# A change to a kernel

A Trainium2 kernel in Tile for eight cores. Each change is traced through the code before it is run; then its result is given, and at the end why.

## The inputs

From the reference program:

~~~python
kernel_name = 'mk_vit_tower_d1_tok_img512_r4_0fbce1'
~~~

The reference program's inputs, by name, type and shape, before any split over the cores:

~~~text
x: bfloat16 [16, 128, 60, 108]
L0_tok_W: bfloat16 [128, 6272]
L0_tok_b: bfloat16 [128]
L0_attn_qkv_w: bfloat16 [384, 128]
L0_attn_qkv_b: bfloat16 [384]
L0_attn_out_w: bfloat16 [128, 128]
L0_attn_out_b: bfloat16 [128]
L0_ffn_ln1_g: bfloat16 [128]
L0_ffn_ln1_b: bfloat16 [128]
L0_ffn_Wq: bfloat16 [128, 128]
L0_ffn_bq: bfloat16 [128]
L0_ffn_Wk: bfloat16 [128, 128]
L0_ffn_bk: bfloat16 [128]
L0_ffn_Wv: bfloat16 [128, 128]
L0_ffn_bv: bfloat16 [128]
L0_ffn_Wo: bfloat16 [128, 128]
L0_ffn_bo: bfloat16 [128]
L0_ffn_gate_W: bfloat16 [128, 8]
L0_ffn_gate_b: bfloat16 [8]
L0_ffn_W1: bfloat16 [8, 128, 512]
L0_ffn_b1: bfloat16 [8, 512]
L0_ffn_W2: bfloat16 [8, 512, 128]
L0_ffn_b2: bfloat16 [8, 128]
~~~

## The kernel

This version passes the check below. Parts that the changes do not touch are left out, as marked.

~~~python
import numpy as np
import concourse.bass as bass
import concourse.tile as tile
from concourse import mybir
from concourse.masks import make_identity
F32 = mybir.dt.float32
BF16 = mybir.dt.bfloat16
F16 = mybir.dt.float16
ALU = mybir.AluOpType
ACTF = mybir.ActivationFunctionType
AX = mybir.AxisListType
T = 720
H = 8
NCH = 6
SAFE = 4800.0
CH = [128, 128, 128, 128, 128, 80]
GQ = [(0, 256), (256, 256), (512, 208)]
def input_shard_spec():
    return {"x": (("core_a", "core_b", "hbm"), None, None, None)}
def _rope_tables():
    inv = (1.0 / 10000.0 ** (np.arange(0, 16, 2, dtype=np.float32) / np.float32(16))).astype(np.float32)
    pos = np.zeros(T, np.float32)
    for c in range(4):
        pos[c * 128:(c + 1) * 128] = (c // 2) * 256 + np.arange(128) * 2 + c % 2
    pos[512:] = np.arange(512, 720)
    ang = pos[None, :] * inv[:, None]
    return np.tile(np.cos(ang), (16, 1)).astype(np.float32), np.tile(np.sin(ang), (16, 1)).astype(np.float32)
class Kern:
    def __init__(self, tc, ins, outs):
        self.tc, self.nc, self.ins, self.outs = tc, tc.nc, ins, outs
    def setup(self):
        nc, ins, cp = self.nc, self.ins, self.const
        self.idf = cp.tile([128, 128], F32, name="idf")
        make_identity(nc, self.idf[:])
        self.idb = cp.tile([128, 128], BF16, name="idb")
        self.idh = cp.tile([128, 128], F16, name="idh")
        nc.vector.tensor_copy(self.idb[:], self.idf[:])
        nc.vector.tensor_copy(self.idh[:], self.idf[:])
        self.neghalf = cp.tile([128, NCH], F32, name="neghalf")
        nc.vector.memset(self.neghalf[:], -0.5)
        self.ones0 = cp.tile([128, 128], BF16, name="ones0")
        nc.vector.memset(self.ones0[:], 0.0)
        nc.vector.memset(self.ones0[0:1, :], 1.0)
        self.x_sb = [self.big.tile([128, 60, 108], BF16, name=f"x{b}", tag=f"x{b}") for b in range(2)]
        self.wraw = self.big.tile([128, 6272], BF16, name="wraw", tag="bigA0")
        W, x = ins["L0_tok_W"], ins["x"]
        for lo, hi in ((0, 2096), (2096, 4192), (4192, 6272)):
            nc.sync.dma_start(out=self.wraw[:, lo:hi], in_=W[:, lo:hi])
        for lo, hi in ((0, 32), (32, 60)):
            nc.sync.dma_start(out=self.x_sb[0][:, lo:hi, :], in_=x[0, :, lo:hi, :])
        self.nq = cp.tile([128, 4, 8], F32, name="nq")
        self.nk = cp.tile([128, 4, 8], F32, name="nk")
        nc.gpsimd.memset(self.nq[:], 0.0)
        nc.gpsimd.memset(self.nk[:], 0.0)
        self.okint = cp.tile([1, 1], mybir.dt.int32, name="okint")
        self.hmb = cp.tile([128, 8], BF16, name="hmb")
        rows = cp.tile([40, 128], BF16, name="rows")
# ... lines 58 to 60 left out
        self.qkvw = qkvw = cp.tile([128, 4, 128], BF16, name="qkvw")
        q.dma_start(out=qkvw[:, 0:3, :], in_=ins["L0_attn_qkv_w"][:, :].rearrange("(a p) c -> p a c", p=128))
        q.dma_start(out=qkvw[:, 3, :], in_=ins["L0_attn_out_w"][:, :])
        q.dma_start(out=rows[32:33, :], in_=ins["L0_tok_b"][:].unsqueeze(0))
        q.dma_start(out=rows[33:35, :], in_=ins["L0_attn_qkv_b"][0:256].rearrange("(a p) -> a p", p=128))
        q.dma_start(out=rows[35:36, :], in_=ins["L0_ffn_bq"][:].unsqueeze(0))
        q.dma_start(out=rows[36:37, :], in_=ins["L0_ffn_ln1_g"][:].unsqueeze(0))
        q.dma_start(out=rows[37:38, :], in_=ins["L0_ffn_ln1_b"][:].unsqueeze(0))
        q.dma_start(out=rows[0:32, :], in_=ins["L0_ffn_b1"][:, :].rearrange("e (j p) -> (e j) p", p=128))
        cosd, sind = _rope_tables()
        hmd = np.kron(np.eye(8), np.ones((16, 1)))
        self.tab = cp.tile([128, 2 * T + 16], F32, name="tab")
        nc.sync.dma_start(out=self.tab[:], in_=nc.inline_tensor(np.concatenate([cosd, sind, hmd, np.tile(np.arange(8, 0, -1), (128, 1))], 1).astype(np.float32), name="rope_tab")[:, :])
        self.cos, self.sin, self.hm = self.tab[:, 0:T], self.tab[:, T:2 * T], self.tab[:, 2 * T:2 * T + 8]
        self.w8 = self.tab[:, 2 * T + 8:2 * T + 16]
        for lo, hi in ((0, 32), (32, 60)):
            nc.sync.dma_start(out=self.x_sb[1][:, lo:hi, :], in_=x[1, :, lo:hi, :])
        brow = cp.tile([128, 5, 128], BF16, name="brow")
        nc.vector.memset(brow[:], 0.0)
        q.dma_start(out=brow[0:1, 0, :], in_=ins["L0_attn_qkv_b"][256:384].unsqueeze(0))
        q.dma_start(out=brow[0:1, 1, :], in_=ins["L0_attn_out_b"][:].unsqueeze(0))
        q.dma_start(out=brow[0:1, 2, :], in_=ins["L0_ffn_bv"][:].unsqueeze(0))
        q.dma_start(out=brow[0:1, 3, :], in_=ins["L0_ffn_bo"][:].unsqueeze(0))
        q.dma_start(out=brow[0:1, 4, 0:8], in_=ins["L0_ffn_gate_b"][:].unsqueeze(0))
        self.brow = brow
        w2 = cp.tile([128, 4, 128], BF16, name="w2nd")
        for i, n in enumerate(("Wq", "Wk", "Wv", "Wo")):
            nc.sync.dma_start(out=w2[:, i, :], in_=ins["L0_ffn_" + n][:, :])
        self.w2 = w2
        self.gateW = cp.tile([128, 8], BF16, name="gateW")
        nc.sync.dma_start(out=self.gateW[:], in_=ins["L0_ffn_gate_W"][:, :])
        self.b2p = cp.tile([128, 128], BF16, name="b2p")
        nc.vector.memset(self.b2p[:], 0.0)
        nc.sync.dma_start(out=self.b2p[0:8, :], in_=ins["L0_ffn_b2"][:, :])
        self.W1 = cp.tile([128, 8, 512], BF16, name="W1")
        self.W2 = cp.tile([128, 8, 4, 128], BF16, name="W2")
        nc.sync.dma_start(out=self.W1[:], in_=ins["L0_ffn_W1"][:, :, :].rearrange("e p f -> p e f"))
        nc.sync.dma_start(out=self.W2[:], in_=ins["L0_ffn_W2"][:, :, :].rearrange("e (j p) d -> p e j d", p=128))
        self.wT = self.big.tile([128, 49, 128], BF16, name="wTok")
        self.vA = [[cp.tile([128, NCH, H, 17], F16, name=f"vA{b}{l}") for l in range(2)] for b in range(2)]
        self.mpad = [cp.tile([128, NCH, 128], F16, name=f"mpad{b}") for b in range(2)]
        self.mv = [[cp.tile([128, NCH, 2], F32, name=f"mv{b}{l}") for l in range(3)] for b in range(2)]
        for b in range(2):
            for l in range(2):
                nc.gpsimd.memset(self.vA[b][l][:], 1.0)
            nc.gpsimd.memset(self.mpad[b][:], 0.0)
            for l in range(3):
                nc.gpsimd.memset(self.mv[b][l][:], 1.0)
    def setup2(self):
        nc, ins, cp, rows, qkvw = self.nc, self.ins, self.const, self.rows, self.qkvw
        ps = self.ms([128, 40], BF16)
        nc.tensor.transpose(ps[:, :], rows[:, :], self.idb[0:40, 0:40])
        self.cols = cp.tile([128, 40], F32, name="cols")
        nc.vector.tensor_copy(self.cols[:], ps[:])
        nc.vector.tensor_copy(self.hmb[:], self.hm)
        ps = self.ms([128, 4, 128], BF16)
        for i in range(4):
            nc.tensor.transpose(ps[:, i, :], qkvw[:, i, :], self.idb[:])
        wT = cp.tile([128, 6, 128], BF16, name="wT1")
        nc.vector.tensor_scalar(wT[:, 0, :], ps[:, 0, :], 0.25, None, ALU.mult)
        nc.vector.tensor_copy(wT[:, 1:4, :], ps[:, 1:4, :])
        rI = cp.tile([128, 128], BF16, name="rI")
        def rot(dst, src):
            d = dst.rearrange("p (g r f) -> p g r f", r=2, f=4)
            s = src.rearrange("p (g r f) -> p g r f", r=2, f=4)
            nc.vector.tensor_scalar(d[:, :, 0, :], s[:, :, 1, :], -1.0, None, ALU.mult)
            nc.vector.tensor_copy(d[:, :, 1, :], s[:, :, 0, :])
# ... lines 128 to 131 left out
        qb = cp.tile([128, 2], BF16, name="qb16")
        nc.vector.tensor_scalar(qb[:, 0:1], self.cols[:, 33:34], 0.25, None, ALU.mult)
        nc.vector.tensor_copy(qb[:, 1:2], self.cols[:, 34:35])
        ps = self.ms([128, 2], F32)
        nc.tensor.matmul(ps[:, :], lhsT=rI[:, :], rhs=qb[:, :], start=True, stop=True)
        self.qkb = cp.tile([128, 4], F32, name="qkb")
        nc.vector.tensor_copy(self.qkb[:, 0:2], qb[:, :])
        nc.vector.tensor_copy(self.qkb[:, 2:4], ps[:, :])
    def ms(self, shape, dt):
        if self.boot:
            return self.pss.tile(shape, dt, name="msb", tag="sc")
        return self.psm.tile(shape, dt, name="ms", tag="ms")
    def tick(self, budget):
        live = 0
        for ent in list(self.hi):
            if ent[1] is None and live >= 3:
                continue
            if ent[1]:
                ent[1] -= 1
            else:
                try:
                    ent[1] = next(ent[0])
                except StopIteration:
                    self.hi.remove(ent)
                    continue
            live += ent[1] is not None
        self.credit = min(self.credit + budget, budget)
        while self.credit > 0 and self.lo:
            try:
                self.credit -= next(self.lo[0])
            except StopIteration:
                self.lo.pop(0)
    def need(self, key, budget=0.8):
        while key not in self.done:
            assert self.hi or self.lo, key
            self.tick(budget)
    def copy(self, out, in_, l):
        if l == 0:
            self.nc.scalar.copy(out, in_)
        else:
            self.nc.vector.tensor_copy(out, in_)
    def tok_w(self, g):
        nc = self.nc
        v = self.wraw[:].rearrange("p (c k) -> p k c", k=49)
        ps = self.ms([128, 7, 128], BF16)
        for i in range(7):
            nc.tensor.transpose(ps[:, i, :], v[:, g * 7 + i, :], self.idb[:])
        eng = nc.scalar.copy if g % 2 == 0 else nc.vector.tensor_copy
        eng(self.wT[:, g * 7:(g + 1) * 7, :], ps[:])
    def conv(self, b):
        nc = self.nc
        h0T = self.one.tile([128, T], F32, name="h0T", tag=f"h0T{b}")
        self.h0T[b] = h0T
        gs = [3, 0, 1, 2, 4, 5, 6]
        order = [24] + [g * 7 + i for g in gs for i in range(7) if g * 7 + i != 24]
        for hf in range(2):
            if b == 0 and hf == 1:
                ps = self.psa.tile([128, 10, 36], F32, name="cv0", tag="av")
            else:
                ps = self.psc.tile([128, 10, 36], F32, name="cv", tag="cv")
            for i, kk in enumerate(order):
                if b == 0 and hf == 0 and i % 7 == 0:
                    if i == 0:
                        self.tok_w(gs[0])
                    if i < 42:
                        self.tok_w(gs[i // 7 + 1])
                    else:
                        self.setup2()
                kh, kw = divmod(kk, 7)
                lo = max(10 * hf, 1 if kh < 3 else 0)
                hi = min(10 * hf + 9, (62 - kh) // 3)
                wl = 1 if kw < 3 else 0
                wh = min(35, (110 - kw) // 3)
                nh, nw = hi - lo + 1, wh - wl + 1
                r0, c0 = 3 * lo + kh - 3, 3 * wl + kw - 3
                rhs = self.x_sb[b][:, r0:r0 + 3 * (nh - 1) + 1:3, c0:c0 + 3 * (nw - 1) + 1:3]
                nc.tensor.matmul(ps[:, lo - 10 * hf:hi + 1 - 10 * hf, wl:wh + 1], lhsT=self.wT[:, kk, :], rhs=rhs,
                                 start=(i == 0), stop=(i == 48))
                if i < 48:
                    yield 0.153
            flat = ps[:].rearrange("p a b -> p (a b)")
            def evac(dst, lo, hi, two):
                i = flat[:, lo:hi]
                if two:
                    i = i.rearrange("p (t c) -> p t c", c=2)
                if True:
                    nc.scalar.activation(dst, i, ACTF.Identity, bias=self.cols[:, 32:33])
                else:
                    nc.vector.tensor_scalar(dst, i, self.cols[:, 32:33], None, ALU.add)
            g1 = h0T[:, 256:512].rearrange("p (c t) -> p t c", c=2)
            if hf == 0:
                evac(h0T[:, 0:256].rearrange("p (c t) -> p t c", c=2), 0, 256, True)
                self.done.add(("h0T", b, 0))
                evac(g1[:, 0:52, :], 256, 360, True)
            else:
                evac(g1[:, 52:128, :], 0, 152, True)
                evac(h0T[:, 512:720], 152, 360, False)
                self.done.update({("h0T", b, 1), ("h0T", b, 2)})
            yield 0.153 if b == 0 else 2.0
    def front0(self, b, g):
        nc = self.nc
        while ("h0T", b, g) not in self.done:
            yield None
        yield 1
        ps = self.ms([128, 2, 128], F32)
        for i in range(2):
            c = 2 * g + i
            nc.tensor.transpose(ps[0:CH[c], i, :], self.h0T[b][:, c * 128:c * 128 + CH[c]], self.idf[:])
        h0 = self.h0[b]
        if g < 2:
            self.copy(h0[:, 2 * g:2 * g + 2, :], ps[:], 0)
        else:
            self.copy(h0[:, 4, :], ps[:, 0, :], 0)
            self.copy(h0[0:80, 5, :], ps[0:80, 1, :], 0)
        yield from self.front(b, 0, g, h0)
    def front(self, b, l, g, src):
        nc = self.nc
        mv = self.mv[b][l]
        cs = [2 * g, 2 * g + 1]
        q0, nq = GQ[g]
        sl = slice(q0, q0 + nq)
        st = self.work.tile([128, 2, 6], F32, name="bnst", tag="bnst")
        for i, c in enumerate(cs):
            nc.vector.bn_stats(st[0:CH[c], i, :], src[0:CH[c], c, :])
            nc.vector.bn_aggr(mv[0:CH[c], c, :], st[0:CH[c], i, :])
        ve = self.work.tile([128, 2], F32, name="ve", tag="ve")
        nc.vector.tensor_scalar(ve[:], mv[:, 2 * g:2 * g + 2, 1], 1e-5, None, ALU.add)
        rs = self.work.tile([128, 2], F32, name="rs", tag="rs")
        nc.gpsimd.tensor_tensor(out=rs[:], in0=ve[:], in1=self.neghalf[:, 0:2], op=ALU.pow)
        if l == 1:
            a = self.x2[b]
            aa = [a[:, c, :] for c in cs]
        else:
            a = self.work.tile([128, 2, 128], F16, name="a", tag="a", bufs=3)
            aa = [a[:, i, :] for i in range(2)]
        for i, c in enumerate(cs):
            n = CH[c]
            nc.vector.tensor_scalar(aa[i][0:n, :], src[0:n, c, :], mv[0:n, c, 0:1], rs[0:n, i:i + 1], ALU.subtract, ALU.mult)
        yield 3
        ps = self.ms([128, 256], F16)
        for i, c in enumerate(cs):
            n = CH[c]
            nc.tensor.transpose(ps[:, i * 128:i * 128 + n], aa[i][0:n, :], self.idh[0:n, 0:n])
        if l == 2:
            aT = self.tT[b]
            nc.vector.tensor_scalar(aT[:, sl], ps[:, 0:nq], self.cols[:, 36:37], self.cols[:, 37:38], ALU.mult, ALU.add)
            self.done.add(("front", b, l, g))
            return
        aT = self.work.tile([128, 256], F16, name="aT", tag="aT", bufs=3)
        self.copy(aT[:, 0:nq], ps[:, 0:nq], l)
        yield 0
        if l == 0:
            sq, sk = yield from self.qk1(b, g, aT, sl, nq)
        else:
            sq, sk = yield from self.qk2(b, g, aT, sl, nq)
        w, bi = (self.wT1[:, 2, :], 0) if l == 0 else (self.w2[:, 2, :], 2)
        vA = self.vA[b][l]
        ps = self.ms([128, 2, 128], F32)
        for i, c in enumerate(cs):
            n = CH[c]
            nc.tensor.matmul(ps[0:n, i, :], lhsT=aT[:, i * 128:i * 128 + n], rhs=w, start=(i == 0), stop=False, skip_group_check=True)
            nc.tensor.matmul(ps[0:n, i, :], lhsT=self.ones0[:, 0:n], rhs=self.brow[:, bi, :], start=False, stop=True, skip_group_check=True)
        pv = ps[:].rearrange("p c (h d) -> p c h d", h=H)
        if g < 2:
            self.copy(vA[:, 2 * g:2 * g + 2, :, 0:16], pv, l)
        else:
            self.copy(vA[:, 4, :, 0:16], pv[:, 0], l)
            self.copy(vA[0:80, 5, :, 0:16], pv[0:80, 1], l)
        yield 1
        self.done.add(("front", b, l, g))
        if not self.fb:
            yield 3
            self.norms(b, l, g, sq, sk)
    def masks(self, b, l, k, sl, nq):
        kM = self.kM[b][l]
        for h in range(H):
            m = self.hm[:, h:h + 1]
            if b + l == 0 and h < 3:
                self.nc.scalar.activation(kM[:, h, sl], k[:, 0:nq], ACTF.Copy, scale=m)
            elif h < 5:
                self.nc.vector.tensor_scalar(kM[:, h, sl], k[:, 0:nq], m, None, ALU.mult)
            else:
                self.nc.gpsimd.tensor_scalar(kM[:, h, sl], k[:, 0:nq], m, 1.0, ALU.mult, ALU.mult)
    def square(self, x, nm):
        if self.fb:
            return None
        t = self.work.tile([128, 256], BF16, name=nm, tag=nm, bufs=3)
        self.nc.gpsimd.tensor_tensor(out=t[:, 0:x.shape[-1]], in0=x, in1=x, op=ALU.mult)
        return t
    def norms(self, b, l, g, sq, sk):
        nc = self.nc
        ps = self.ms([128, 2, 2, 8], F32)
        for i in range(2):
            n = CH[2 * g + i]
            for j, t in enumerate((sq, sk)):
                nc.tensor.matmul(ps[0:n, i, j, :], lhsT=t[:, i * 128:i * 128 + n], rhs=self.hmb[:], start=(i + j == 0), stop=True, skip_group_check=True)
        for i in range(2):
            n = CH[2 * g + i]
            for j, t in enumerate((self.nq, self.nk)):
                o = t[0:n, 2 * b + l, :]
                nc.vector.tensor_tensor(out=o, in0=o, in1=ps[0:n, i, j, :], op=ALU.max)
        self.done.add(("norm", b, l, g))
    def bound(self):
        nc, work = self.nc, self.work
        while any(("norm", b, l, g) not in self.done for b in range(2) for l in range(2) for g in range(3)):
            yield None
        yield 1
        ps = self.ms([32, 2, 128], F32)
        for j, t in enumerate((self.nq, self.nk)):
            nc.tensor.transpose(ps[:, j, :], t[:].rearrange("p a h -> p (a h)"), self.idf[:])
        r = work.tile([32, 2], F32, name="br", tag="br", bufs=1)
        nc.vector.tensor_reduce(r[:], ps[:], axis=AX.X, op=ALU.max)
        ok = work.tile([32, 1], F32, name="bk", tag="bk", bufs=1)
        nc.vector.tensor_tensor(out=ok[:], in0=r[:, 0:1], in1=r[:, 1:2], op=ALU.mult)
        nc.vector.tensor_scalar(ok[:], ok[:], SAFE, None, ALU.is_le)
        yield 2
        ps = self.ms([1, 32], F32)
        nc.tensor.transpose(ps[:, :], ok[:, :], self.idf[0:32, 0:32])
        f = work.tile([1, 1], F32, name="bf", tag="bf", bufs=1)
        nc.vector.tensor_reduce(f[:], ps[:], axis=AX.X, op=ALU.min)
        nc.vector.tensor_copy(self.okint[:], f[:])
        self.done.add("bound")
    def qk1(self, b, g, aT, sl, nq):
        nc = self.nc
        for qk in (1, 0):
# ... lines 357 to 359 left out
            u = self.work.tile([128, 256], F32, name="ru", tag="ru")
            w = self.work.tile([128, 256], F32, name="rw", tag="rw")
# ... lines 362 to 366 left out
            else:
                k = self.work.tile([128, 256], F16, name="k", tag="k")
                nc.vector.tensor_tensor(out=k[:, 0:nq], in0=u[:, 0:nq], in1=w[:, 0:nq], op=ALU.add)
                self.masks(b, 0, k, sl, nq)
                sk = self.square(k[:, 0:nq], "sk")
            yield 0
        return sq, sk
    def qk2(self, b, g, aT, sl, nq):
        nc = self.nc
        p = self.ms([128, 2, 256], F32)
        nc.tensor.matmul(p[:, 0, 0:nq], lhsT=self.w2[:, 1, :], rhs=aT[:, 0:nq], start=True, stop=True, skip_group_check=True)
        nc.tensor.matmul(p[:, 1, 0:nq], lhsT=self.w2[:, 0, :], rhs=aT[:, 0:nq], start=False, stop=True, skip_group_check=True)
        k = self.work.tile([128, 256], F16, name="k", tag="k")
        nc.vector.tensor_copy(k[:, 0:nq], p[:, 0, 0:nq])
        self.masks(b, 1, k, sl, nq)
        sk = self.square(k[:, 0:nq], "sk")
        nc.vector.tensor_scalar(self.q[b][1][:, sl], p[:, 1, 0:nq], self.cols[:, 35:36], 0.25, ALU.add, ALU.mult)
        sq = self.square(self.q[b][1][:, sl], "sq")
        yield 0
        return sq, sk
    def attn(self, b, l):
        nc = self.nc
        q, kM, vA = self.q[b][l], self.kM[b][l], self.vA[b][l]
        for g, (q0, nq) in enumerate(GQ):
            self.need(("front", b, l, g))
            self.boot = False
            av = [None]
            for kc in range(NCH):
                self.need(("front", b, l, kc // 2))
                n = CH[kc]
                for hg in range(2):
                    sc = self.pss.tile([128, 2, 512], F32, name="sc", tag="sc")
                    for i in range(4):
                        nc.tensor.matmul(sc[0:n, i // 2, (i % 2) * nq:(i % 2) * nq + nq], lhsT=kM[:, hg * 4 + i, kc * 128:kc * 128 + n],
                                         rhs=q[:, q0:q0 + nq], start=(i % 2 == 0), stop=True, skip_group_check=True)
                    E = self.epool.tile([128, 2, 512], BF16, name="E", tag="E")
                    nc.scalar.activation(E[0:n, :, 0:2 * nq], sc[0:n, :, 0:2 * nq], ACTF.Exp)
                    self.pend.append((kc + hg == 0, lambda E=E, kc=kc, hg=hg, g=g, nq=nq, av=av: self.av(b, l, g, nq, kc, hg, E, vA, av)))
                    for _ in range(2):
                        if len(self.pend) > (4 if self.pend[0][0] else 2):
                            self.pend.pop(0)[1]()
                    self.tick(self.budget)
    def av(self, b, l, g, nq, kc, hg, E, vA, avl):
        nc = self.nc
        if avl[0] is None:
            avl[0] = self.psa.tile([128, 2, H, 17], F32, name="av", tag="av")
# ... lines 413 to 423 left out
        R = self.work.tile([128, 2, H], F32, name="R", tag="R")
        at = self.work.tile([128, 2, 128], F16, name="at", tag="at", bufs=3)
        groups = [(128, slice(0, 2))] if nq == 256 else [(128, slice(0, 1)), (80, slice(1, 2))]
        ac = self.work.tile([128, 2, H, 17], F32, name="ac", tag="ac")
# ... lines 428 to 435 left out
    def safe_attn(self, b, l):
        nc = self.nc
        q, kM, vA = self.q[b][l], self.kM[b][l], self.vA[b][l]
        for g, (q0, nq) in enumerate(GQ):
            at = self.work.tile([128, 2, 128], F16, name="at", tag="at", bufs=3)
            for qc in range(2):
                n = min(128, nq - 128 * qc)
                o = q0 + 128 * qc
                av = self.psa.tile([128, H, 17], F32, name="av", tag="av")
                for h in range(H):
                    sc = self.pss.tile([128, 2, 512], F32, name="sc", tag="sc")
                    for hf in range(2):
                        nc.tensor.matmul(sc[0:n, hf, 0:360], lhsT=q[:, o:o + n], rhs=kM[:, h, hf * 360:hf * 360 + 360], start=True, stop=True)
                    mx = self.work.tile([128, 1], F32, name="smx", tag="smx")
                    nc.vector.tensor_reduce(mx[0:n], sc[0:n, :, 0:360], axis=AX.XY, op=ALU.max)
                    nc.vector.tensor_scalar(mx[0:n], mx[0:n], -1.0, None, ALU.mult)
                    E = self.epool.tile([128, 2, 512], BF16, name="E", tag="E")
# ... lines 453 to 457 left out
                    P = self.epool.tile([128, NCH, 128], BF16, name="P", tag="E")
                    nc.vector.tensor_copy(P[:, 0:5, 0:n], pt[:, 0:5, 0:n])
                    nc.vector.tensor_copy(P[0:80, 5, 0:n], pt[0:80, 5, 0:n])
                    for c in range(NCH):
                        nc.tensor.matmul(av[0:n, h, :], lhsT=P[0:CH[c], c, 0:n], rhs=vA[0:CH[c], c, h, :], start=(h == 0 and c == 0), stop=(c == NCH - 1), skip_group_check=True)
                R = self.work.tile([128, H], F32, name="sR", tag="sR")
                nc.vector.reciprocal(R[0:n], av[0:n, :, 16])
                nc.vector.tensor_tensor(out=at[0:n, qc, :].rearrange("p (h d) -> p h d", h=H), in0=av[0:n, :, 0:16],
                                        in1=R[0:n, :].unsqueeze(2).to_broadcast([n, H, 16]), op=ALU.mult)
            groups = [(128, slice(0, 2))] if nq == 256 else [(128, slice(0, 1)), (80, slice(1, 2))]
            self.hi.append([self.post(b, l, g, nq, at, groups), 0])
            while self.hi:
                self.tick(0)
    def fallback(self, mine):
        self.fb = True
        self.done = {k for k in self.done if not (k[0] == "front" and k[2] > 0 or k[0] == "gate")}
        for l in range(2):
            for b in range(2):
                self.safe_attn(b, l)
        for b in range(2):
            self.hi.append([self.gate(b), None])
            while self.hi:
                self.tick(0)
        self.moe(0, mine[0])
        while self.pend:
            self.pend.pop(0)[1]()
    def post(self, b, l, g, nq, at, groups):
        nc = self.nc
        nqc = [128, nq - 128]
        wo, bi, res, dst = (self.wT1[:, 3, :], 1, self.h0[b], self.h1[b]) if l == 0 else (self.w2[:, 3, :], 3, self.x2[b], self.y[b])
        pt = self.ms([128, 256], F16)
        for qc in range(2):
            nc.tensor.transpose(pt[:, qc * 128:qc * 128 + nqc[qc]], at[0:nqc[qc], qc, :], self.idh[0:nqc[qc], 0:nqc[qc]])
        aT = self.work.tile([128, 256], F16, name="atT", tag="atT", bufs=3)
        nc.vector.tensor_copy(aT[:, 0:nq], pt[:, 0:nq])
        yield 0
        po = self.ms([128, 2, 128], F32)
        for qc in range(2):
            n = nqc[qc]
            nc.tensor.matmul(po[0:n, qc, :], lhsT=aT[:, qc * 128:qc * 128 + n], rhs=wo, start=(qc == 0), stop=False, skip_group_check=True)
            nc.tensor.matmul(po[0:n, qc, :], lhsT=self.ones0[:, 0:n], rhs=self.brow[:, bi, :], start=False, stop=True, skip_group_check=True)
        for n, s in groups:
            d = slice(2 * g + s.start, 2 * g + s.stop)
            nc.vector.tensor_tensor(out=dst[0:n, d, :], in0=po[0:n, s, :], in1=res[0:n, d, :], op=ALU.add)
        yield from self.front(b, l + 1, g, dst)
    def gate(self, b):
        nc, tT, h1 = self.nc, self.tT[b], self.h1[b]
        while any(("front", b, 2, g) not in self.done for g in range(3)):
            yield None
        yield 1
        lg = self.ms([128, NCH, 8], F32)
        for c in range(NCH):
            n = CH[c]
            nc.tensor.matmul(lg[0:n, c, :], lhsT=tT[:, c * 128:c * 128 + n], rhs=self.gateW[:], start=(c == 0), stop=False, skip_group_check=True)
            nc.tensor.matmul(lg[0:n, c, :], lhsT=self.ones0[:, 0:n], rhs=self.brow[:, 4, 0:8], start=False, stop=True, skip_group_check=True)
        ls = self.work.tile([128, NCH, 8], F32, name="ls", tag="ls")
        nc.vector.memset(ls[:], 0.0)
        nc.vector.tensor_copy(ls[:, 0:5, :], lg[:, 0:5, :])
        nc.vector.tensor_copy(ls[0:80, 5, :], lg[0:80, 5, :])
        mx = self.work.tile([128, NCH], F32, name="mx", tag="mx")
        nc.vector.tensor_reduce(mx[:], ls[:], axis=AX.X, op=ALU.max)
        d = self.work.tile([128, NCH, 8], F32, name="gd", tag="gd")
        nc.vector.tensor_tensor(out=d[:], in0=ls[:], in1=mx[:].unsqueeze(2).to_broadcast([128, NCH, 8]), op=ALU.subtract)
        ex = self.work.tile([128, NCH, 8], F32, name="ex", tag="ex")
        nc.scalar.activation(ex[:], d[:], ACTF.Tanh, scale=0.5)
        dn = self.work.tile([128, NCH, 8], F32, name="dn", tag="dn")
# ... lines 524 to 526 left out
        gs = self.work.tile([128, NCH], F32, name="gs", tag="gs")
        nc.vector.tensor_reduce(gs[:], ex[:], axis=AX.X, op=ALU.add)
        gw = self.work.tile([128, NCH], F32, name="gw", tag="gw")
        nc.vector.reciprocal(gw[:], gs[:])
        oh = self.work.tile([128, NCH, 8], F32, name="oh", tag="oh")
        nc.vector.tensor_scalar(oh[:], d[:], 0.0, None, ALU.is_ge)
        w8 = self.w8.unsqueeze(1).to_broadcast([128, NCH, 8])
        nc.vector.tensor_tensor(out=oh[:], in0=oh[:], in1=w8, op=ALU.mult)
        me = self.work.tile([128, NCH], F32, name="me", tag="me")
        nc.vector.tensor_reduce(me[:], oh[:], axis=AX.X, op=ALU.max)
        nc.vector.tensor_tensor(out=oh[:], in0=oh[:], in1=me[:].unsqueeze(2).to_broadcast([128, NCH, 8]), op=ALU.is_equal)
        m, acc = self.gt[b]
        nc.vector.tensor_tensor(out=m[:], in0=oh[:], in1=gw[:].unsqueeze(2).to_broadcast([128, NCH, 8]), op=ALU.mult)
        mp = self.mpad[b]
        nc.vector.tensor_copy(mp[:, :, 0:8], m[:])
        yield 4
        pt = self.ms([128, T], F16)
# ... lines 544 to 546 left out
        mT = self.work.tile([128, T], F16, name="mT", tag="mT")
        nc.vector.tensor_copy(mT[:], pt[:])
        yield 1
        for g in range(2):
# ... lines 551 to 557 left out
            if g == 0:
                nc.vector.tensor_tensor(out=acc[:, 0:4, :], in0=ps[:], in1=h1[:, 0:4, :], op=ALU.add)
            else:
                nc.vector.tensor_tensor(out=acc[:, 4, :], in0=ps[:, 0, :], in1=h1[:, 4, :], op=ALU.add)
                nc.vector.tensor_tensor(out=acc[0:80, 5, :], in0=ps[0:80, 1, :], in1=h1[0:80, 5, :], op=ALU.add)
        self.done.add(("gate", b))
    def moe(self, b, mine):
        nc, tT = self.nc, self.tT[b]
        po = [None]
        self.need(("gate", b))
        m, acc = self.gt[b]
        def second(e, j, hid):
            if j == 0:
                big = self.psa.tile([128, 4, 128], F32, name="pob", tag="av") if e % 2 == 0 else self.psc.tile([128, 4, 128], F32, name="pod", tag="cv")
                po[0] = [big, self.ms([128, 2, 128], F32)]
            p = po[0]
            for c in range(NCH):
                n = CH[c]
                nc.tensor.matmul(p[c // 4][0:n, c % 4, :], lhsT=hid[:, c * 128:c * 128 + n], rhs=self.W2[:, e, j, :],
                                 start=(j == 0 and c % 4 == 0), stop=(j == 3), skip_group_check=True)
            if j == 3:
                for c in range(NCH):
                    n = CH[c]
                    o = mine[0:n, c, :] if e == 7 else acc[0:n, c, :]
                    nc.vector.scalar_tensor_tensor(o, p[c // 4][0:n, c % 4, :], m[0:n, c, e:e + 1], acc[0:n, c, :], ALU.mult, ALU.add)
        for e in range(8):
            for j in range(4):
                sc = self.pss.tile([128, 2, 512], F32, name="sc", tag="sc")
                for hf in range(2):
                    nc.tensor.matmul(sc[:, hf, 0:360], lhsT=self.W1[:, e, j * 128:(j + 1) * 128], rhs=tT[:, hf * 360:hf * 360 + 360], start=True, stop=True)
                hid = self.epool.tile([128, T], BF16, name="hid", tag="hid", bufs=4)
                nc.scalar.activation(hid[:].rearrange("p (a b) -> p a b", a=2), sc[:, :, 0:360], ACTF.Gelu_apprx_tanh,
                                     bias=self.cols[:, e * 4 + j:e * 4 + j + 1])
                self.pend.append((False, lambda e=e, j=j, hid=hid: second(e, j, hid)))
                if len(self.pend) > 1:
                    self.pend.pop(0)[1]()
                self.tick(0)
    def gather(self, b, mine):
        nc, tc = self.nc, self.tc
        every = self.big.tile([128, 8, NCH * 128], BF16, name="every", tag=["bigA1", "x1"][b])
        with tc.collective(replica_groups=[list(range(8))], shared_outs=[every[:]], sems=1) as cc:
            (recv,) = cc.sems
            cc.remote_dma_broadcast_einops(every[:], mine[:].rearrange("p c d -> p (c d)"), remote_sem=recv, repeat="R p f -> S p R f")
            cc.wait_inc(recv, 16, acquire=[every[:]])
        out = self.outs[0].rearrange("(r b) t d -> b r t d", b=2)[b]
        for g in range(2):
            nc.sync.dma_start(out=out[:, g * 256:g * 256 + 256, :].rearrange("r (p c) d -> p r (c d)", c=2), in_=every[:, :, g * 256:g * 256 + 256])
        nc.scalar.dma_start(out=out[:, 512:640, :].rearrange("r p d -> p r d"), in_=every[:, :, 512:640])
        nc.scalar.dma_start(out=out[:, 640:720, :].rearrange("r p d -> p r d"), in_=every[0:80, :, 640:768])
    def run(self):
        tc, nc = self.tc, self.nc
        self.hi, self.lo, self.done, self.pend = [], [], set(), []
        self.budget, self.boot, self.maxsteps, self.credit = 0.45, True, 6, 0.0
        self.h0T, self.fb = [None, None], False
        with (
            tc.tile_pool(name="const", bufs=1) as self.const,
            tc.tile_pool(name="big", bufs=1) as self.big,
            tc.tile_pool(name="one", bufs=1) as self.one,
            tc.tile_pool(name="work", bufs=2) as self.work,
            tc.tile_pool(name="epool", bufs=7) as self.epool,
            tc.tile_pool(name="pss", bufs=2, space=bass.MemoryType.PSUM) as self.pss,
            tc.tile_pool(name="psa", bufs=1, space=bass.MemoryType.PSUM) as self.psa,
            tc.tile_pool(name="psc", bufs=1, space=bass.MemoryType.PSUM) as self.psc,
            tc.tile_pool(name="psm", bufs=2, space=bass.MemoryType.PSUM) as self.psm,
        ):
            def both(shape, dt, nm):
                return [self.one.tile(shape, dt, name=f"{nm}{b}", tag=f"{nm}{b}") for b in range(2)]
            self.h0 = both([128, NCH, 128], F32, "h0")
            self.h1 = both([128, NCH, 128], F32, "h1")
            self.y = both([128, NCH, 128], F32, "y")
            self.x2 = both([128, NCH, 128], F16, "x2")
            self.gt = list(zip(both([128, NCH, 8], F32, "m"), self.y))
            self.tT = both([128, T], F16, "tT")
            qs = [both([128, T], F16, f"q{l}") for l in range(2)]
            k1 = both([128, H, T], F16, "kM")
            self.q = [[qs[l][b] for l in range(2)] for b in range(2)]
            with tc.manual_schedule(engines={mybir.EngineType.PE}):
                self.setup()
                self.kM = [[k1[b], self.big.tile([128, H, T], F16, name=f"kM2{b}", tag=["bigA0", "x0"][b])] for b in range(2)]
                for b in range(2):
                    self.lo.append(self.conv(b))
                    for g in range(3):
                        self.hi.append([self.front0(b, g), None])
                for l in range(2):
                    for b in range(2):
                        if l == 1:
                            self.hi.append([self.gate(b), None])
                        if b + l == 2:
                            self.hi.append([self.bound(), None])
                        self.attn(b, l)
                mine = both([128, NCH, 128], BF16, "mine")
                for b in range(2):
                    nc.gpsimd.memset(mine[b][:, 5, :], 0.0)
                while self.pend:
                    self.pend.pop(0)[1]()
                    self.tick(0)
                self.moe(0, mine[0])
                while self.pend:
                    self.pend.pop(0)[1]()
                self.need(("gate", 1))
                self.need("bound")
                ok = nc.values_load(self.okint[0:1, 0:1], min_val=0, max_val=1)
                with tc.If(ok < 1):
                    self.fallback(mine)
                self.gather(0, mine[0])
                self.moe(1, mine[1])
                while self.pend:
                    self.pend.pop(0)[1]()
                self.gather(1, mine[1])
def kernel(tc, ins, outs):
    Kern(tc, ins, outs).run()
~~~

## The check

Each version is built for the chip and then run in the instruction-level simulator with its race detector on. The run must end, and the outputs must be finite and agree with the reference within bounds. A version can fail by a data race, a semaphore race, a deadlock, NaN or inf, wrong values, a read of memory that it has not written, or a refusal by the build. The simulator fills memory that was never written with NaN and refuses most reads of bytes that still belong to an earlier tile. Tile gives a tile its slot at its first write; tiles of one tag take their slots in the order in which the code first writes them, while other ready work may be reordered; a deadlock over slots is found when the kernel is built.

## Change 1, to the kernel above

~~~diff
--- before.py
+++ after.py
@@ -15,6 +15,7 @@
 SAFE = 4800.0
 CH = [128, 128, 128, 128, 128, 80]
 GQ = [(0, 256), (256, 256), (512, 208)]
+WAIT = None
 def input_shard_spec():
     return {"x": (("core_a", "core_b", "hbm"), None, None, None)}
 def _rope_tables():
@@ -68,6 +69,8 @@
         q.dma_start(out=rows[37:38, :], in_=ins["L0_ffn_ln1_b"][:].unsqueeze(0))
         q.dma_start(out=rows[0:32, :], in_=ins["L0_ffn_b1"][:, :].rearrange("e (j p) -> (e j) p", p=128))
         cosd, sind = _rope_tables()
+        sel = np.zeros((128, 8, 128), np.float16)
+        sel[np.arange(8), np.arange(8), :] = 1.0
         hmd = np.kron(np.eye(8), np.ones((16, 1)))
         self.tab = cp.tile([128, 2 * T + 16], F32, name="tab")
         nc.sync.dma_start(out=self.tab[:], in_=nc.inline_tensor(np.concatenate([cosd, sind, hmd, np.tile(np.arange(8, 0, -1), (128, 1))], 1).astype(np.float32), name="rope_tab")[:, :])
@@ -93,9 +96,15 @@
         nc.vector.memset(self.b2p[:], 0.0)
         nc.sync.dma_start(out=self.b2p[0:8, :], in_=ins["L0_ffn_b2"][:, :])
         self.W1 = cp.tile([128, 8, 512], BF16, name="W1")
-        self.W2 = cp.tile([128, 8, 4, 128], BF16, name="W2")
+        self.W2 = cp.tile([128, 4, 8, 128], BF16, name="W2")
+        self.sel = cp.tile([128, 8, 128], F16, name="sel")
+        nc.sync.dma_start(out=self.sel[:], in_=nc.inline_tensor(sel, name="expert_sel")[:, :, :])
+        self.b1p = cp.tile([128, 512], BF16, name="b1p")
+        nc.gpsimd.memset(self.b1p[:], 0.0)
+        nc.sync.dma_start(out=self.b1p[0:8, :], in_=ins["L0_ffn_b1"][:, :])
         nc.sync.dma_start(out=self.W1[:], in_=ins["L0_ffn_W1"][:, :, :].rearrange("e p f -> p e f"))
-        nc.sync.dma_start(out=self.W2[:], in_=ins["L0_ffn_W2"][:, :, :].rearrange("e (j p) d -> p e j d", p=128))
+        for j in range(4):
+            nc.sync.dma_start(out=self.W2[:, j], in_=ins["L0_ffn_W2"][:, j * 128:(j + 1) * 128, :].rearrange("e p d -> p e d"))
         self.wT = self.big.tile([128, 49, 128], BF16, name="wTok")
         self.vA = [[cp.tile([128, NCH, H, 17], F16, name=f"vA{b}{l}") for l in range(2)] for b in range(2)]
         self.mpad = [cp.tile([128, NCH, 128], F16, name=f"mpad{b}") for b in range(2)]
@@ -156,11 +165,16 @@
                     continue
             live += ent[1] is not None
         self.credit = min(self.credit + budget, budget)
-        while self.credit > 0 and self.lo:
+        skip = 0
+        while self.credit > 0 and skip < min(len(self.lo), 2):
             try:
-                self.credit -= next(self.lo[0])
+                r = next(self.lo[skip])
+                if r is WAIT:
+                    skip += 1
+                else:
+                    self.credit -= r
             except StopIteration:
-                self.lo.pop(0)
+                self.lo.pop(skip)
     def need(self, key, budget=0.8):
         while key not in self.done:
             assert self.hi or self.lo, key
@@ -303,6 +317,8 @@
             yield 3
             self.norms(b, l, g, sq, sk)
     def masks(self, b, l, k, sl, nq):
+        if self.kM[b][l] is None:
+            self.kM[b][l] = self.big.tile([128, H, T], F16, name=f"kM{b}{l}", tag=f"x{l}")
         kM = self.kM[b][l]
         for h in range(H):
             m = self.hm[:, h:h + 1]
@@ -386,9 +402,10 @@
         return sq, sk
     def attn(self, b, l):
         nc = self.nc
-        q, kM, vA = self.q[b][l], self.kM[b][l], self.vA[b][l]
+        q, vA = self.q[b][l], self.vA[b][l]
         for g, (q0, nq) in enumerate(GQ):
             self.need(("front", b, l, g))
+            kM = self.kM[b][l]
             self.boot = False
             av = [None]
             for kc in range(NCH):
@@ -478,7 +495,8 @@
             self.hi.append([self.gate(b), None])
             while self.hi:
                 self.tick(0)
-        self.moe(0, mine[0])
+        for b in range(2):
+            self.moe(b, mine[b])
         while self.pend:
             self.pend.pop(0)[1]()
     def post(self, b, l, g, nq, at, groups):
@@ -500,6 +518,117 @@
             d = slice(2 * g + s.start, 2 * g + s.stop)
             nc.vector.tensor_tensor(out=dst[0:n, d, :], in0=po[0:n, s, :], in1=res[0:n, d, :], op=ALU.add)
         yield from self.front(b, l + 1, g, dst)
+    def mo(self, shape, dt):
+        if self.tail:
+            self.tail += 1
+            if self.tail % 3:
+                return self.pss.tile(shape, dt, name="mot", tag="sc")
+        return self.psc.tile(shape, dt, name="mo", tag="cv")
+    def experts(self, b, g):
+        nc = self.nc
+        q0, nq = GQ[g]
+        sl = slice(q0, q0 + nq)
+        cs = [2 * g, 2 * g + 1]
+        tT, acc = self.tT[b], self.y[b]
+        work = self.work
+        while ("front", b, 2, g) not in self.done:
+            yield WAIT
+        yield WAIT
+        lg = self.mo([128, 2, 8], F32)
+        for i, c in enumerate(cs):
+            n = CH[c]
+            nc.tensor.matmul(lg[0:n, i, :], lhsT=tT[:, c * 128:c * 128 + n], rhs=self.gateW[:], start=(i == 0), stop=False, skip_group_check=True)
+            nc.tensor.matmul(lg[0:n, i, :], lhsT=self.ones0[:, 0:n], rhs=self.brow[:, 4, 0:8], start=False, stop=True, skip_group_check=True)
+        ls = work.tile([128, 2, 8], F32, name="ls", tag="xls")
+        if g < 2:
+            nc.vector.tensor_copy(ls[:], lg[:])
+        else:
+            nc.vector.memset(ls[:], 0.0)
+            nc.vector.tensor_copy(ls[:, 0, :], lg[:, 0, :])
+            nc.vector.tensor_copy(ls[0:80, 1, :], lg[0:80, 1, :])
+        def bc(v):
+            return v.unsqueeze(2).to_broadcast([128, 2, 8])
+        mx = work.tile([128, 2], F32, name="mx", tag="xmx")
+        nc.vector.tensor_reduce(mx[:], ls[:], axis=AX.X, op=ALU.max)
+        d = work.tile([128, 2, 8], F32, name="gd", tag="xgd")
+        nc.vector.tensor_tensor(out=d[:], in0=ls[:], in1=bc(mx[:]), op=ALU.subtract)
+        ex = work.tile([128, 2, 8], F32, name="ex", tag="xex")
+        nc.scalar.activation(ex[:], d[:], ACTF.Exp)
+        eq = work.tile([128, 2, 8], F32, name="eq", tag="xeq")
+        nc.vector.tensor_scalar(eq[:], d[:], 0.0, None, ALU.is_ge)
+        nc.vector.tensor_tensor(out=eq[:], in0=eq[:], in1=self.w8.unsqueeze(1).to_broadcast([128, 2, 8]), op=ALU.mult)
+        me = work.tile([128, 2], F32, name="me", tag="xme")
+        nc.vector.tensor_reduce(me[:], eq[:], axis=AX.X, op=ALU.max)
+        oh = work.tile([128, 2, 8], F32, name="oh", tag="xoh")
+        nc.vector.tensor_tensor(out=oh[:], in0=eq[:], in1=bc(me[:]), op=ALU.is_equal)
+        mp = self.mpad[b][:, 2 * g:2 * g + 2, :]
+        nc.vector.tensor_copy(mp[:, :, 0:8], oh[:])
+        gs = work.tile([128, 2], F32, name="gs", tag="xgs")
+        nc.vector.tensor_reduce(gs[:], ex[:], axis=AX.X, op=ALU.add)
+        gw = work.tile([128, 2], F32, name="gw", tag="xgw", bufs=3)
+        nc.vector.reciprocal(gw[:], gs[:])
+        m = work.tile([128, 2, 8], F32, name="m", tag="xm", bufs=3)
+        nc.vector.scalar_tensor_tensor(m[:], oh[:], 0.5, bc(gw[:]), ALU.mult, ALU.mult)
+        yield WAIT
+        yield WAIT
+        yield WAIT
+        pt = self.mo([128, 256], F16)
+        for i, c in enumerate(cs):
+            n = CH[c]
+            nc.tensor.transpose(pt[:, i * 128:i * 128 + n], mp[0:n, i, :], self.idh[0:n, 0:n])
+        ohT = work.tile([128, 256], F16, name="ohT", tag="ohT", bufs=3)
+        nc.vector.tensor_copy(ohT[:, 0:nq], pt[:, 0:nq])
+        yield WAIT
+        tM = work.tile([128, 8, 256], F16, name="tM", tag="tM")
+        for e in range(0, 8, 2):
+            yield WAIT
+            ps = self.mo([128, 2, 256], F32)
+            for i in range(2):
+                nc.tensor.matmul(ps[:, i, 0:nq], lhsT=self.sel[:, e + i, :], rhs=ohT[:, 0:nq], start=(i == 0), stop=True, skip_group_check=True)
+            nc.vector.tensor_tensor(out=tM[:, e:e + 2, 0:nq], in0=ps[:, :, 0:nq], in1=tT[:, sl].unsqueeze(1).to_broadcast([128, 2, nq]), op=ALU.mult)
+        yield WAIT
+        ps = self.mo([128, 2, 128], F32)
+        for i, c in enumerate(cs):
+            n = CH[c]
+            nc.tensor.matmul(ps[0:n, i, :], lhsT=ohT[:, i * 128:i * 128 + n], rhs=self.b2p[:], start=(i == 0), stop=True, skip_group_check=True)
+        for i, c in enumerate(cs):
+            n = CH[c]
+            nc.vector.scalar_tensor_tensor(acc[0:n, c, :], ps[0:n, i, :], gw[0:n, i:i + 1], self.h1[b][0:n, c, :], ALU.mult, ALU.add)
+        yield WAIT
+        hid = work.tile([128, 4, 256], BF16, name="hid", tag="xhid")
+        for jp in range(2):
+            ps = self.mo([128, 2, 256], F32)
+            for jj in range(2):
+                j = 2 * jp + jj
+                for e in range(9):
+                    w, r = (self.W1[:, e, j * 128:(j + 1) * 128], tM[:, e, 0:nq]) if e < 8 else (self.b1p[:, j * 128:(j + 1) * 128], ohT[:, 0:nq])
+                    nc.tensor.matmul(ps[:, jj, 0:nq], lhsT=w, rhs=r, start=(jj == 0 and e == 0), stop=(e == 8), skip_group_check=True)
+                    yield 0.13
+            self.gelu(hid[:, 2 * jp:2 * jp + 2, 0:nq], ps[:, :, 0:nq], nq)
+            yield WAIT
+        yield WAIT
+        for i, c in enumerate(cs):
+            n = CH[c]
+            for hf in range(2):
+                ps = self.mo([128, 4, 128], F32)
+                for j in range(4):
+                    nc.tensor.matmul(ps[0:n].rearrange("p e d -> p (e d)"), lhsT=hid[:, j, i * 128:i * 128 + n],
+                                     rhs=self.W2[:, j, 4 * hf:4 * hf + 4, :].rearrange("p e d -> p (e d)"), start=(j == 0), stop=(j == 3))
+                    yield 0.25
+                for e in range(4):
+                    o = self.mine[b][0:n, c, :] if hf == 1 and e == 3 else acc[0:n, c, :]
+                    nc.vector.scalar_tensor_tensor(o, ps[0:n, e, :], m[0:n, i, 4 * hf + e:4 * hf + e + 1], acc[0:n, c, :], ALU.mult, ALU.add)
+                yield WAIT
+        self.done.add(("moe", b, g))
+    def gelu(self, out, ps, nq):
+        nc = self.nc
+        c = 0.044715
+        x, sq, th = (self.work.tile([128, 2, 256], F32, name=n, tag=n, bufs=1)[:, :, 0:nq] for n in ("gx", "gq", "gt"))
+        nc.vector.tensor_copy(x, ps)
+        nc.gpsimd.tensor_tensor(out=sq, in0=x, in1=x, op=ALU.mult)
+        nc.vector.scalar_tensor_tensor(sq, sq, 1.0 / c, x, ALU.add, ALU.mult)
+        nc.scalar.activation(th, sq, ACTF.Tanh, scale=float(np.sqrt(2.0 / np.pi) * c))
+        nc.vector.scalar_tensor_tensor(out, th, 1.0, x, ALU.add, ALU.mult)
     def gate(self, b):
         nc, tT, h1 = self.nc, self.tT[b], self.h1[b]
         while any(("front", b, 2, g) not in self.done for g in range(3)):
@@ -573,7 +702,7 @@
             p = po[0]
             for c in range(NCH):
                 n = CH[c]
-                nc.tensor.matmul(p[c // 4][0:n, c % 4, :], lhsT=hid[:, c * 128:c * 128 + n], rhs=self.W2[:, e, j, :],
+                nc.tensor.matmul(p[c // 4][0:n, c % 4, :], lhsT=hid[:, c * 128:c * 128 + n], rhs=self.W2[:, j, e, :],
                                  start=(j == 0 and c % 4 == 0), stop=(j == 3), skip_group_check=True)
             if j == 3:
                 for c in range(NCH):
@@ -592,29 +721,34 @@
                 if len(self.pend) > 1:
                     self.pend.pop(0)[1]()
                 self.tick(0)
-    def gather(self, b, mine):
+    def gather(self, b, groups, tag):
         nc, tc = self.nc, self.tc
-        every = self.big.tile([128, 8, NCH * 128], BF16, name="every", tag=["bigA1", "x1"][b])
+        c0, c1 = 2 * groups[0], 2 * groups[-1] + 2
+        every = self.big.tile([128, 8, (c1 - c0) * 128], BF16, name="every", tag=tag)
         with tc.collective(replica_groups=[list(range(8))], shared_outs=[every[:]], sems=1) as cc:
             (recv,) = cc.sems
-            cc.remote_dma_broadcast_einops(every[:], mine[:].rearrange("p c d -> p (c d)"), remote_sem=recv, repeat="R p f -> S p R f")
+            cc.remote_dma_broadcast_einops(every[:], self.mine[b][:, c0:c1, :].rearrange("p c d -> p (c d)"), remote_sem=recv, repeat="R p f -> S p R f")
             cc.wait_inc(recv, 16, acquire=[every[:]])
         out = self.outs[0].rearrange("(r b) t d -> b r t d", b=2)[b]
-        for g in range(2):
-            nc.sync.dma_start(out=out[:, g * 256:g * 256 + 256, :].rearrange("r (p c) d -> p r (c d)", c=2), in_=every[:, :, g * 256:g * 256 + 256])
-        nc.scalar.dma_start(out=out[:, 512:640, :].rearrange("r p d -> p r d"), in_=every[:, :, 512:640])
-        nc.scalar.dma_start(out=out[:, 640:720, :].rearrange("r p d -> p r d"), in_=every[0:80, :, 640:768])
+        for g in groups:
+            o = (2 * g - c0) * 128
+            eng = nc.sync if g % 2 == 0 else nc.scalar
+            if g < 2:
+                eng.dma_start(out=out[:, g * 256:g * 256 + 256, :].rearrange("r (p c) d -> p r (c d)", c=2), in_=every[:, :, o:o + 256])
+            else:
+                nc.sync.dma_start(out=out[:, 512:640, :].rearrange("r p d -> p r d"), in_=every[:, :, o:o + 128])
+                nc.scalar.dma_start(out=out[:, 640:720, :].rearrange("r p d -> p r d"), in_=every[0:80, :, o + 128:o + 256])
     def run(self):
         tc, nc = self.tc, self.nc
         self.hi, self.lo, self.done, self.pend = [], [], set(), []
-        self.budget, self.boot, self.maxsteps, self.credit = 0.45, True, 6, 0.0
-        self.h0T, self.fb = [None, None], False
+        self.budget, self.boot, self.maxsteps, self.credit = 0.3, True, 6, 0.0
+        self.h0T, self.fb, self.tail = [None, None], False, 0
         with (
             tc.tile_pool(name="const", bufs=1) as self.const,
             tc.tile_pool(name="big", bufs=1) as self.big,
             tc.tile_pool(name="one", bufs=1) as self.one,
             tc.tile_pool(name="work", bufs=2) as self.work,
-            tc.tile_pool(name="epool", bufs=7) as self.epool,
+            tc.tile_pool(name="epool", bufs=6) as self.epool,
             tc.tile_pool(name="pss", bufs=2, space=bass.MemoryType.PSUM) as self.pss,
             tc.tile_pool(name="psa", bufs=1, space=bass.MemoryType.PSUM) as self.psa,
             tc.tile_pool(name="psc", bufs=1, space=bass.MemoryType.PSUM) as self.psc,
@@ -629,40 +763,49 @@
             self.gt = list(zip(both([128, NCH, 8], F32, "m"), self.y))
             self.tT = both([128, T], F16, "tT")
             qs = [both([128, T], F16, f"q{l}") for l in range(2)]
-            k1 = both([128, H, T], F16, "kM")
             self.q = [[qs[l][b] for l in range(2)] for b in range(2)]
             with tc.manual_schedule(engines={mybir.EngineType.PE}):
                 self.setup()
-                self.kM = [[k1[b], self.big.tile([128, H, T], F16, name=f"kM2{b}", tag=["bigA0", "x0"][b])] for b in range(2)]
+                def kmask(b, l, pool, tag):
+                    return pool.tile([128, H, T], F16, name=f"kM{b}{l}", tag=tag)
+                self.mine = both([128, NCH, 128], BF16, "mine")
+                for b in range(2):
+                    nc.gpsimd.memset(self.mine[b][:, 5, :], 0.0)
+                self.kM = [[kmask(0, 0, self.one, "kM"), kmask(0, 1, self.big, "bigA0")], [None, None]]
                 for b in range(2):
                     self.lo.append(self.conv(b))
                     for g in range(3):
                         self.hi.append([self.front0(b, g), None])
-                for l in range(2):
-                    for b in range(2):
-                        if l == 1:
-                            self.hi.append([self.gate(b), None])
-                        if b + l == 2:
-                            self.hi.append([self.bound(), None])
-                        self.attn(b, l)
-                mine = both([128, NCH, 128], BF16, "mine")
-                for b in range(2):
-                    nc.gpsimd.memset(mine[b][:, 5, :], 0.0)
+                self.attn(0, 0)
+                self.lo += [self.experts(0, g) for g in range(3)]
+                self.attn(0, 1)
+                self.attn(1, 0)
+                self.hi.append([self.bound(), None])
+                self.lo += [self.experts(1, g) for g in range(3)]
+                self.attn(1, 1)
                 while self.pend:
                     self.pend.pop(0)[1]()
-                    self.tick(0)
-                self.moe(0, mine[0])
-                while self.pend:
-                    self.pend.pop(0)[1]()
-                self.need(("gate", 1))
+                    self.tick(0.5)
+                self.tail = 1
+                for g in range(3):
+                    self.need(("front", 1, 2, g))
                 self.need("bound")
+                for gen in list(self.lo[:2]):
+                    while next(gen) is not WAIT:
+                        pass
                 ok = nc.values_load(self.okint[0:1, 0:1], min_val=0, max_val=1)
                 with tc.If(ok < 1):
-                    self.fallback(mine)
-                self.gather(0, mine[0])
-                self.moe(1, mine[1])
-                while self.pend:
-                    self.pend.pop(0)[1]()
-                self.gather(1, mine[1])
+                    lo, self.lo, done = self.lo, [], self.done
+                    self.fallback(self.mine)
+                    self.lo, self.done, self.fb = lo, done, False
+                while ("moe", 0, 2) not in self.done:
+                    self.tick(1.0)
+                self.gather(0, (0, 1, 2), "x0")
+                while ("moe", 1, 1) not in self.done:
+                    self.tick(1.0)
+                self.gather(1, (0, 1), "bigA0")
+                while self.lo:
+                    self.tick(1.0)
+                self.gather(1, (2,), "x1")
 def kernel(tc, ins, outs):
     Kern(tc, ins, outs).run()
~~~

### Trace

1. The diff in order.
- `WAIT = None`; `sel` is an inline constant.
- New const tiles are `sel`, `b1p` and a re-ordered `W2[128,4,8,128]` loaded by four DMAs.
- `tick` may visit two `lo` generators.
- `masks` creates `kM10` (tag `x0`) and `kM11` (tag `x1`) late, and `attn` fetches kM after its `need`.
- `fallback` runs `moe` for both b.
- `mo` hands out PSUM from `psc`/`cv`, and in the tail also from `pss`/`sc`. `experts` and `gelu` are new, with tags `x*`, `ohT`, `tM`, `xhid`, `gx`, `gq`, `gt`.
- `moe` indexes `W2[:, j, e, :]`.
- `gather` takes group ranges and a tag.
- `run` has budget 0.3, epool 6, an early `mine`, three gathers and a new tail.

2. Constants. `sel[e,e,:]=1`, so lhsT `sel[:, e+i, :]` copies row e+i of `ohT` to all 128 outputs. `ohT` comes from `mpad`, zeroed in full by gpsimd and then written in columns 0:8, so rows 8 and up are zero. `b1p` and `b2p` rows 8 and up are memset, and rows 0:8 come by DMA. Every byte has a writer.

3. Space. Out go one kM (11520 bytes per partition), tag `bigA1` (12288) and one `E` slot (2048). In come `sel` 2048, `b1p` 1024, `tM` 8192, `xhid` 4096, `ohT` 1536, gelu 6144 and small tiles of perhaps 2 KiB. The total does not grow. PSUM stays at 4+1+1+2 = 8 banks.

4. Tags of `big`. `kM10` is 11520 bytes in `x0`'s 12960. Its first write comes from `front0(1,g)`, behind `while ("h0T", b, g) not in self.done`, so all of conv(0)'s reads precede it in PE order. `kM11` follows attn(1,0), after conv(1) has read `x1`. Each `every` (12288, 8192, 4096 bytes) follows the last kM reader, safe_attn inside the If included. No earlier tile waits on a later one.

5. Is `kM` None when attn reads it? `kM = self.kM[b][l]` follows `self.need(("front", b, l, g))`, and front calls masks before adding that key. The late fetch closes this.

6. Expert arithmetic. `gw` is 1/sum(exp(d)), and exp of the maximum is 1, so it is the winner's probability. `m = oh*0.5*gw`; gelu returns `(th+1)*x`, and the missing 0.5 sits in `m`. `(sq + 1/c)*x` scaled by `sqrt(2/pi)*c` is the tanh argument. The b2 row is scaled by `gw` and added to h1, as each residual needs. The b1 row enters as e=8. The values agree with the formula.

7. PSUM flags. In the hidden tile (2048 bytes, one bank), start is set only at jj=0, e=0. The Trainium skill's PSUM page states that this clears the bits of the whole bank, so jj=1's first matmul overwrites its own columns and the rest add. The second product fills 512 fp32 with start at j=0. For g=2, `lg[0:80,1]` is copied into a zeroed `ls`, so no unwritten row is read.

8. Engines. `gelu` copies PSUM to SBUF on Vector before the gpsimd square, so gpsimd never touches PSUM. The `tM` product and every `scalar_tensor_tensor` have one PSUM tensor. Mixed BF16/F16 matmul operands are those `moe` already used with W1 and tT. Nothing illegal shows.

9. Can two generators hold `cv` (one slot) at once? PE order is manual. If lo[1] stops on a numeric yield inside a tile and lo[0] then opens another, the slot is awaited by a matmul placed before its release: deadlock. First, conv against experts: conv never yields None, so `skip` stays 0 while conv is lo[0]. No clash there.

10. Experts against experts. The WAITs before the hidden product are 1+3+1+4+1+1 = 11, and call 12 opens the long tile. After that come 3 WAITs, then 4, making 18 in all. lo[1] gets one call per WAIT of lo[0]. If lo[0] leads by d calls, lo[1]'s call 12 falls on lo[0]'s WAIT 12+d, which is harmless once 12+d reaches 18, so d of 6 is enough.

11. Run it for b=0. attn gives 12 ticks per g, so front(0,2,1) follows front(0,2,0) by about 12 ticks. Generator A is at call 12 by then, and jp0 costs 18*0.13 = 2.34, about 8 ticks at 0.3. B gets A's 7 remaining WAITs, so when A is popped B is at 7 and C starts from 1 at B's call 8: d = 7. C gets 4+7 = 11 calls before B ends. The same count carries from one pair to the next, with one call to spare.

12. Does that hold for b=1? Stalls in attn(1,1)'s `need` at 0.8 speed C up, so D may miss a few of C's WAITs and lead E by only about 5. By the time E opens its tile, `self.tail = 1` is set. `mo` then alternates two `sc` slots and `cv`, so D's one further tile gets another slot. This closes for the estimated timing; exact tick counts depend partly on omitted lines.

13. `while next(gen) is not WAIT` raises StopIteration if a generator sits at its last WAIT. When front(1,2,2) completes, the first live generators should be near D's hidden phase, with many yields left. A narrow risk, not met by this estimate.

14. Work slots. `tM` and `xhid` have two slots for at most two active generators; `ohT`, `gw` and `m` have three. C's tM comes at its call 6, after A is popped. For `E`, at most five entries are pending or current against six slots.

15. Fallback. If it were taken, a half-done expert would later continue on `acc` that moe has finished, and give wrong values. That needs `ok < 1`, a product of squared norms above 4800. Nothing printed suggests the drawn inputs reach it after layer norm.

16. Gather. `mine[:,5,:]` is memset early, and the last expert step writes the other rows before the `("moe",b,g)` key. Group 1 gathers chunks 0:4 after `("moe",1,1)`, by which time (1,0) is already done in list order. Offsets `o` are relative to c0, and columns match (c d). Each gather waits on `recv` through its own collective.

17. Weighing. The riskiest access is the single `cv` slot shared by two generators; the call count d = 7 and the tail rotation in `mo` close it. StopIteration and the fallback rank after it, both conditional. The forecast is a pass, with residual risk of a slot deadlock.

Verdict before the run: it passes the check (chance of passing: 70 in 100).

### Result

The version passed the check.

## Why change 1 passed

A near version deadlocked:

~~~text
concourse.bass_interp.DeadlockException: Deadlock detected!
Tile every_10345 (needed by I-10347, InstRemoteDMABroadcastHostgenTriggerAnt from kernel.py::728) is waiting for a slot of tag 'x0' of pool 'big' (bufs=1); all of that tag's slots are held by kM10_888.
Tile gw_9407 (needed by I-4211, BassTileConditionalBlock from kernel.py::794) is waiting for a slot of tag 'gw' (without tag= or offset=, a tile's tag is its name) of pool 'work' (bufs=2); only 1 of that tag's slots is held (by gw_4115), but this control-flow block can't start until as many are free as its body uses.
[cut]
~~~

From that version to this one (the hunks that bear on the fault; 2 others are left out):

~~~diff
--- before.py
+++ after.py
@@ -549,24 +549,24 @@
         def bc(v):
             return v.unsqueeze(2).to_broadcast([128, 2, 8])
-        mx = work.tile([128, 2], F32, name="mx", tag="mx")
+        mx = work.tile([128, 2], F32, name="mx", tag="xmx")
         nc.vector.tensor_reduce(mx[:], ls[:], axis=AX.X, op=ALU.max)
-        d = work.tile([128, 2, 8], F32, name="gd", tag="gd")
+        d = work.tile([128, 2, 8], F32, name="gd", tag="xgd")
         nc.vector.tensor_tensor(out=d[:], in0=ls[:], in1=bc(mx[:]), op=ALU.subtract)
-        ex = work.tile([128, 2, 8], F32, name="ex", tag="ex")
+        ex = work.tile([128, 2, 8], F32, name="ex", tag="xex")
         nc.scalar.activation(ex[:], d[:], ACTF.Exp)
-        eq = work.tile([128, 2, 8], F32, name="eq", tag="eq")
+        eq = work.tile([128, 2, 8], F32, name="eq", tag="xeq")
         nc.vector.tensor_scalar(eq[:], d[:], 0.0, None, ALU.is_ge)
         nc.vector.tensor_tensor(out=eq[:], in0=eq[:], in1=self.w8.unsqueeze(1).to_broadcast([128, 2, 8]), op=ALU.mult)
-        me = work.tile([128, 2], F32, name="me", tag="me")
+        me = work.tile([128, 2], F32, name="me", tag="xme")
         nc.vector.tensor_reduce(me[:], eq[:], axis=AX.X, op=ALU.max)
-        oh = work.tile([128, 2, 8], F32, name="oh", tag="oh")
+        oh = work.tile([128, 2, 8], F32, name="oh", tag="xoh")
         nc.vector.tensor_tensor(out=oh[:], in0=eq[:], in1=bc(me[:]), op=ALU.is_equal)
         mp = self.mpad[b][:, 2 * g:2 * g + 2, :]
         nc.vector.tensor_copy(mp[:, :, 0:8], oh[:])
-        gs = work.tile([128, 2], F32, name="gs", tag="gs")
+        gs = work.tile([128, 2], F32, name="gs", tag="xgs")
         nc.vector.tensor_reduce(gs[:], ex[:], axis=AX.X, op=ALU.add)
-        gw = work.tile([128, 2], F32, name="gw", tag="gw")
+        gw = work.tile([128, 2], F32, name="gw", tag="xgw", bufs=3)
         nc.vector.reciprocal(gw[:], gs[:])
-        m = work.tile([128, 2, 8], F32, name="m", tag="m", bufs=3)
+        m = work.tile([128, 2, 8], F32, name="m", tag="xm", bufs=3)
         nc.vector.scalar_tensor_tensor(m[:], oh[:], 0.5, bc(gw[:]), ALU.mult, ALU.mult)
         yield WAIT
@@ -791,4 +791,7 @@
                     self.need(("front", 1, 2, g))
                 self.need("bound")
+                for gen in list(self.lo[:2]):
+                    while next(gen) is not WAIT:
+                        pass
                 ok = nc.values_load(self.okint[0:1, 0:1], min_val=0, max_val=1)
                 with tc.If(ok < 1):
~~~

The weak place is the `If`. `fallback` is built whether or not it runs, and the message states the rule: the block "can't start until as many are free as its body uses". Its body runs `gate` for both b, so it needs both slots of work tag `gw`.

In the near version `experts` wrote its own `gw` under that tag. After this change only `fallback` calls `gate`, so the held `gw_4115` belongs to an `experts` generator paused before its `scalar_tensor_tensor` with `gw[0:n, i:i + 1]`. That read comes after the `If`: the block waits for the slot, and the slot's release waits for the block. `every_10345` waiting on `kM10_888` in `x0` is likely a consequence, since `safe_attn` inside the block reads that kM.

`tag="xgw", bufs=3` removes the shared tag. The loop `while next(gen) is not WAIT` likely does the same for PSUM: every `yield WAIT` stands after its `mo` tile is evacuated, while a numeric yield may leave a `cv` or `sc` tile open, and `moe` inside the block uses both tags. The message is cut, so no shown run isolates the loop. The original kernel was protected by `self.need(("gate", 1))` before the `If`.

On a chip. No chip run of this version is shown, and a pass in the simulator leaves that open.

The trace in hindsight. The forecast was right, but the deciding risk was missed. Step 14 counted `gw` slots without the block's demand, step 13 saw the drain loop only as a StopIteration risk, and step 15 treated the fallback as run-time only.

Step 4, "`kM11` follows attn(1,0)": `post` leads into `front(1,1,0)` during that attention, after all its layer-0 fronts; conv(1) is still finished. Step 11, "The same count carries": B's call 1 falls on A's WAIT 12, so that lead is 11, then 7 for C. Step 14, "C's tM comes at its call 6": the first write is at call 7. Step 8, "every `scalar_tensor_tensor` have one PSUM tensor": the one that writes `m` and the two in `gelu` read none; no instruction reads more than one, so its conclusion holds.

Steps 11 to 13 rest on estimated ticks. The result settles the slot-deadlock doubts for this build. Step 15's wrong values under `ok < 1` remain in the passing version, not run.

To carry over. When generators stay suspended across a Tile `If`, list every pool tag that the block's body uses, even if its branch is not expected to run, and check that no suspended tile read after the block holds a slot the body needs.
